# Bi-directional scan sums: from the fourth pair on, GpSimd adds the two pointwise products before TensorE sums, and the first weight splits are interleaved

A Trainium2 kernel in raw Bass, reviewed for correctness before it was run.

## The reference

~~~python
import numpy as np
import jax
import jax.numpy as jnp
def _softmax(x, axis=-1):
    return jax.nn.softmax(x, axis=axis)
def _gelu(x):
    return jax.nn.gelu(x, approximate=True)
def _silu(x):
    return jax.nn.silu(x)
def _sigmoid(x):
    return jax.nn.sigmoid(x)
def _layernorm(x, axis=-1, eps=1e-05):
    m = jnp.mean(x, axis=axis, keepdims=True)
    v = jnp.var(x, axis=axis, keepdims=True)
    return (x - m) / jnp.sqrt(v + eps)
def _scatter_add(tgt, idx, src, axis=0):
    return tgt.at[idx].add(src)
def _segment_sum(src, seg, n):
    return jax.ops.segment_sum(src, seg, n)
kernel_name = 'mk_adaln_ffn_d2_seqx_r8_ae5165'
def setup_inputs(seed: int=0):
    np.random.seed(seed)
    _w = jnp.asarray
    def _rec_inputs():
        import jax
        import jax.numpy as jnp
        _rk = jax.random.key(seed)
        x = -0.000125 + 0.9999 * jax.random.normal(jax.random.fold_in(_rk, 1), (4, 256, 256), jnp.float32)
        _lenS = 256 - jax.random.randint(jax.random.fold_in(_rk, 7), (4,), 0, max(1, 256 // 4) + 1, jnp.int32)
        _lenS2 = 256 - jax.random.randint(jax.random.fold_in(_rk, 8), (4,), 0, max(1, 256 // 4) + 1, jnp.int32)
        fside_BxSxS_0 = -1.52775e-05 + 0.999936 * jax.random.normal(jax.random.fold_in(_rk, 11), (4, 256, 256), jnp.float32)
        cond_512 = -5.03954e-05 + 1.00559 * jax.random.normal(jax.random.fold_in(_rk, 12), (4, 64), jnp.float32)
        return (x, fside_BxSxS_0, cond_512)
    x, fside_BxSxS_0, cond_512 = _rec_inputs()
    def _L0_cond_setup():
        import jax, jax.numpy as jnp
        from jax import lax
        import numpy as np
        B, T, C, TD = (8, 256, 256, 64)
        def _bi_wkv(r, k, v, w, u, time_emb):
            tf = jax.nn.sigmoid(jnp.sum(time_emb, axis=-1))[:, None, None]
            decay = jnp.exp(-jnp.exp(w.astype(jnp.float32)))[None, :] * (0.5 + 0.5 * tf[:, :, 0])
            kf = k.astype(jnp.float32)
            vf = v.astype(jnp.float32)
            ek = jnp.exp(jnp.minimum(kf, 30.0))
            ekv = ek * vf
            def step(carry, x):
                a, b = carry
                ekv_t, ek_t = x
                a = a * decay + ekv_t
                b = b * decay + ek_t
                return ((a, b), (a, b))
            ekv_t = jnp.swapaxes(ekv, 0, 1)
            ek_t = jnp.swapaxes(ek, 0, 1)
            init = (jnp.zeros_like(decay), jnp.zeros_like(decay))
            _, (nf, df) = lax.scan(step, init, (ekv_t, ek_t))
            _, (nb, db) = lax.scan(step, init, (ekv_t, ek_t), reverse=True)
            nf = jnp.swapaxes(nf, 0, 1)
            df = jnp.swapaxes(df, 0, 1)
            nb = jnp.swapaxes(nb, 0, 1)
            db = jnp.swapaxes(db, 0, 1)
            euk = jnp.exp(jnp.minimum(u.astype(jnp.float32)[None, None, :] + kf, 30.0))
            num = nf + nb - ekv + euk * vf
            den = df + db - ek + euk
            base = jax.nn.sigmoid(r.astype(jnp.float32)) * (num / jnp.maximum(den, 1e-08))
            out = base * (0.8 + 0.2 * tf)
            return out.astype(r.dtype)
        key = jax.random.key(seed)
        ks = jax.random.split(key, 6)
        return {'r': jax.random.normal(ks[0], (B, T, C), dtype=jnp.float32), 'k': jax.random.normal(ks[1], (B, T, C), dtype=jnp.float32), 'v': jax.random.normal(ks[2], (B, T, C), dtype=jnp.float32), 'w': jax.random.normal(ks[3], (C,), dtype=jnp.float32), 'u': jax.random.normal(ks[4], (C,), dtype=jnp.float32), 'time_emb': jax.random.normal(ks[5], (B, TD), dtype=jnp.float32)}
    _L0_cond_all = _L0_cond_setup()
    _L0_cond_in = {k: v for k, v in _L0_cond_all.items() if k in ('w', 'u')}
    del _L0_cond_all
    def _L0_ffn_setup():
        import jax, jax.numpy as jnp
        import numpy as np
        Q = 127.0
        def _round_ste(v):
            return v + jax.lax.stop_gradient(jnp.round(v) - v)
        def quantize_rowwise(x):
            absmax = jnp.max(jnp.abs(x), axis=1, keepdims=True)
            q = jnp.clip(_round_ste(x * (Q / absmax)), -Q, Q)
            return (q, absmax)
        def quantize_global(w):
            absmax = jnp.max(jnp.abs(w))
            q = jnp.clip(_round_ste(w * (Q / absmax)), -Q, Q)
            return (q, absmax)
        def int8_matmul_dequant_bias(a_q, b_q_t, state_a, state_b, bias):
            acc = jnp.matmul(a_q, b_q_t)
            return acc * (state_a * state_b / (Q * Q)) + bias
        key = jax.random.key(seed)
        k1, k2, k3, k4, k5 = jax.random.split(key, 5)
        B, S, D, H = (4, 256, 256, 1024)
        x = jax.random.normal(k1, (B, S, D), dtype=jnp.float32)
        W1 = jax.random.normal(k2, (H, D), dtype=jnp.float32) * (1.0 / np.sqrt(D))
        B1 = jax.random.normal(k3, (H,), dtype=jnp.float32) * 0.02
        W2 = jax.random.normal(k4, (D, H), dtype=jnp.float32) * (1.0 / np.sqrt(H))
        B2 = jax.random.normal(k5, (D,), dtype=jnp.float32) * 0.02
        return {'x': x, 'W1': W1, 'B1': B1, 'W2': W2, 'B2': B2}
    _L0_ffn_all = _L0_ffn_setup()
    _L0_ffn_in = {k: v for k, v in _L0_ffn_all.items() if k in ('W1', 'B1', 'W2', 'B2')}
    del _L0_ffn_all
    def _L1_cond_setup():
        import jax, jax.numpy as jnp
        from jax import lax
        import numpy as np
        B, T, C, TD = (8, 256, 256, 64)
        def _bi_wkv(r, k, v, w, u, time_emb):
            tf = jax.nn.sigmoid(jnp.sum(time_emb, axis=-1))[:, None, None]
            decay = jnp.exp(-jnp.exp(w.astype(jnp.float32)))[None, :] * (0.5 + 0.5 * tf[:, :, 0])
            kf = k.astype(jnp.float32)
            vf = v.astype(jnp.float32)
            ek = jnp.exp(jnp.minimum(kf, 30.0))
            ekv = ek * vf
            def step(carry, x):
                a, b = carry
                ekv_t, ek_t = x
                a = a * decay + ekv_t
                b = b * decay + ek_t
                return ((a, b), (a, b))
            ekv_t = jnp.swapaxes(ekv, 0, 1)
            ek_t = jnp.swapaxes(ek, 0, 1)
            init = (jnp.zeros_like(decay), jnp.zeros_like(decay))
            _, (nf, df) = lax.scan(step, init, (ekv_t, ek_t))
            _, (nb, db) = lax.scan(step, init, (ekv_t, ek_t), reverse=True)
            nf = jnp.swapaxes(nf, 0, 1)
            df = jnp.swapaxes(df, 0, 1)
            nb = jnp.swapaxes(nb, 0, 1)
            db = jnp.swapaxes(db, 0, 1)
            euk = jnp.exp(jnp.minimum(u.astype(jnp.float32)[None, None, :] + kf, 30.0))
            num = nf + nb - ekv + euk * vf
            den = df + db - ek + euk
            base = jax.nn.sigmoid(r.astype(jnp.float32)) * (num / jnp.maximum(den, 1e-08))
            out = base * (0.8 + 0.2 * tf)
            return out.astype(r.dtype)
        key = jax.random.key(seed)
        ks = jax.random.split(key, 6)
        return {'r': jax.random.normal(ks[0], (B, T, C), dtype=jnp.float32), 'k': jax.random.normal(ks[1], (B, T, C), dtype=jnp.float32), 'v': jax.random.normal(ks[2], (B, T, C), dtype=jnp.float32), 'w': jax.random.normal(ks[3], (C,), dtype=jnp.float32), 'u': jax.random.normal(ks[4], (C,), dtype=jnp.float32), 'time_emb': jax.random.normal(ks[5], (B, TD), dtype=jnp.float32)}
    _L1_cond_all = _L1_cond_setup()
    _L1_cond_in = {k: v for k, v in _L1_cond_all.items() if k in ('w', 'u')}
    del _L1_cond_all
    def _L1_ffn_setup():
        import jax, jax.numpy as jnp
        import numpy as np
        N_BLOCKS = 6
        DIM = 256
        HIDDEN = 4 * DIM
        LN_EPS = 1e-05
        W_SCALE = 0.02
        def _block(x, w1, b1, w2, b2):
            h = jax.nn.gelu(jnp.einsum('bsd,hd->bsh', x, w1) + b1, approximate=False)
            return jnp.einsum('bsh,dh->bsd', h, w2) + b2 + x
        def _layernorm(x, g, b):
            mu = jnp.mean(x, axis=-1, keepdims=True)
            var = jnp.mean(jnp.square(x - mu), axis=-1, keepdims=True)
            return (x - mu) * jax.lax.rsqrt(var + LN_EPS) * g + b
        key = jax.random.key(seed)
        ks = jax.random.split(key, 4)
        x = jax.random.normal(ks[0], (4, 256, DIM), dtype=jnp.float32)
        W1 = jax.random.normal(ks[1], (N_BLOCKS, HIDDEN, DIM), dtype=jnp.float32) * W_SCALE
        B1 = jnp.zeros((N_BLOCKS, HIDDEN), dtype=jnp.float32)
        W2 = jax.random.normal(ks[2], (N_BLOCKS, DIM, HIDDEN), dtype=jnp.float32) * W_SCALE
        B2 = jnp.zeros((N_BLOCKS, DIM), dtype=jnp.float32)
        LN_G = jnp.ones((N_BLOCKS - 1, DIM), dtype=jnp.float32)
        LN_B = jnp.zeros((N_BLOCKS - 1, DIM), dtype=jnp.float32)
        return {'x': x, 'W1': W1, 'B1': B1, 'W2': W2, 'B2': B2, 'LN_G': LN_G, 'LN_B': LN_B}
    _L1_ffn_all = _L1_ffn_setup()
    _L1_ffn_in = {k: v for k, v in _L1_ffn_all.items() if k in ('W1', 'B1', 'W2', 'B2', 'LN_G', 'LN_B')}
    del _L1_ffn_all
    return {'x': x, 'fside_BxSxS_0': fside_BxSxS_0, 'cond_512': cond_512, 'L0_cond_w': _L0_cond_in['w'], 'L0_cond_u': _L0_cond_in['u'], 'L0_ffn_W1': _L0_ffn_in['W1'], 'L0_ffn_B1': _L0_ffn_in['B1'], 'L0_ffn_W2': _L0_ffn_in['W2'], 'L0_ffn_B2': _L0_ffn_in['B2'], 'L1_cond_w': _L1_cond_in['w'], 'L1_cond_u': _L1_cond_in['u'], 'L1_ffn_W1': _L1_ffn_in['W1'], 'L1_ffn_B1': _L1_ffn_in['B1'], 'L1_ffn_W2': _L1_ffn_in['W2'], 'L1_ffn_B2': _L1_ffn_in['B2'], 'L1_ffn_LN_G': _L1_ffn_in['LN_G'], 'L1_ffn_LN_B': _L1_ffn_in['LN_B']}
def reference(x, fside_BxSxS_0, cond_512, L0_cond_w, L0_cond_u, L0_ffn_W1, L0_ffn_B1, L0_ffn_W2, L0_ffn_B2, L1_cond_w, L1_cond_u, L1_ffn_W1, L1_ffn_B1, L1_ffn_W2, L1_ffn_B2, L1_ffn_LN_G, L1_ffn_LN_B):
    import jax
    import jax.numpy as jnp
    def _L0_cond_ref(r, k, v, w, u, time_emb):
        import jax, jax.numpy as jnp
        from jax import lax
        import numpy as np
        B, T, C, TD = (8, 256, 256, 64)
        def _bi_wkv(r, k, v, w, u, time_emb):
            tf = jax.nn.sigmoid(jnp.sum(time_emb, axis=-1))[:, None, None]
            decay = jnp.exp(-jnp.exp(w.astype(jnp.float32)))[None, :] * (0.5 + 0.5 * tf[:, :, 0])
            kf = k.astype(jnp.float32)
            vf = v.astype(jnp.float32)
            ek = jnp.exp(jnp.minimum(kf, 30.0))
            ekv = ek * vf
            def step(carry, x):
                a, b = carry
                ekv_t, ek_t = x
                a = a * decay + ekv_t
                b = b * decay + ek_t
                return ((a, b), (a, b))
            ekv_t = jnp.swapaxes(ekv, 0, 1)
            ek_t = jnp.swapaxes(ek, 0, 1)
            init = (jnp.zeros_like(decay), jnp.zeros_like(decay))
            _, (nf, df) = lax.scan(step, init, (ekv_t, ek_t))
            _, (nb, db) = lax.scan(step, init, (ekv_t, ek_t), reverse=True)
            nf = jnp.swapaxes(nf, 0, 1)
            df = jnp.swapaxes(df, 0, 1)
            nb = jnp.swapaxes(nb, 0, 1)
            db = jnp.swapaxes(db, 0, 1)
            euk = jnp.exp(jnp.minimum(u.astype(jnp.float32)[None, None, :] + kf, 30.0))
            num = nf + nb - ekv + euk * vf
            den = df + db - ek + euk
            base = jax.nn.sigmoid(r.astype(jnp.float32)) * (num / jnp.maximum(den, 1e-08))
            out = base * (0.8 + 0.2 * tf)
            return out.astype(r.dtype)
        return _bi_wkv(r, k, v, w, u, time_emb)
    def _L0_ffn_ref(x, W1, B1, W2, B2):
        import jax, jax.numpy as jnp
        import numpy as np
        Q = 127.0
        def _round_ste(v):
            return v + jax.lax.stop_gradient(jnp.round(v) - v)
        def quantize_rowwise(x):
            absmax = jnp.max(jnp.abs(x), axis=1, keepdims=True)
            q = jnp.clip(_round_ste(x * (Q / absmax)), -Q, Q)
            return (q, absmax)
        def quantize_global(w):
            absmax = jnp.max(jnp.abs(w))
            q = jnp.clip(_round_ste(w * (Q / absmax)), -Q, Q)
            return (q, absmax)
        def int8_matmul_dequant_bias(a_q, b_q_t, state_a, state_b, bias):
            acc = jnp.matmul(a_q, b_q_t)
            return acc * (state_a * state_b / (Q * Q)) + bias
        X1 = x.reshape(-1, x.shape[-1])
        X1_q, sX1 = quantize_rowwise(X1)
        W1_q, sW1 = quantize_global(W1)
        X2_pre = int8_matmul_dequant_bias(X1_q, W1_q.T, sX1, sW1, B1)
        X2 = jax.nn.gelu(X2_pre, approximate=True)
        X2_q, sX2 = quantize_rowwise(X2)
        W2_q, sW2 = quantize_global(W2)
        out = int8_matmul_dequant_bias(X2_q, W2_q.T, sX2, sW2, B2)
        return out.reshape(*x.shape[:-1], -1)
    def _L1_cond_ref(r, k, v, w, u, time_emb):
        import jax, jax.numpy as jnp
        from jax import lax
        import numpy as np
        B, T, C, TD = (8, 256, 256, 64)
        def _bi_wkv(r, k, v, w, u, time_emb):
            tf = jax.nn.sigmoid(jnp.sum(time_emb, axis=-1))[:, None, None]
            decay = jnp.exp(-jnp.exp(w.astype(jnp.float32)))[None, :] * (0.5 + 0.5 * tf[:, :, 0])
            kf = k.astype(jnp.float32)
            vf = v.astype(jnp.float32)
            ek = jnp.exp(jnp.minimum(kf, 30.0))
            ekv = ek * vf
            def step(carry, x):
                a, b = carry
                ekv_t, ek_t = x
                a = a * decay + ekv_t
                b = b * decay + ek_t
                return ((a, b), (a, b))
            ekv_t = jnp.swapaxes(ekv, 0, 1)
            ek_t = jnp.swapaxes(ek, 0, 1)
            init = (jnp.zeros_like(decay), jnp.zeros_like(decay))
            _, (nf, df) = lax.scan(step, init, (ekv_t, ek_t))
            _, (nb, db) = lax.scan(step, init, (ekv_t, ek_t), reverse=True)
            nf = jnp.swapaxes(nf, 0, 1)
            df = jnp.swapaxes(df, 0, 1)
            nb = jnp.swapaxes(nb, 0, 1)
            db = jnp.swapaxes(db, 0, 1)
            euk = jnp.exp(jnp.minimum(u.astype(jnp.float32)[None, None, :] + kf, 30.0))
            num = nf + nb - ekv + euk * vf
            den = df + db - ek + euk
            base = jax.nn.sigmoid(r.astype(jnp.float32)) * (num / jnp.maximum(den, 1e-08))
            out = base * (0.8 + 0.2 * tf)
            return out.astype(r.dtype)
        return _bi_wkv(r, k, v, w, u, time_emb)
    def _L1_ffn_ref(x, W1, B1, W2, B2, LN_G, LN_B):
        import jax, jax.numpy as jnp
        import numpy as np
        N_BLOCKS = 6
        DIM = 256
        HIDDEN = 4 * DIM
        LN_EPS = 1e-05
        W_SCALE = 0.02
        def _block(x, w1, b1, w2, b2):
            h = jax.nn.gelu(jnp.einsum('bsd,hd->bsh', x, w1) + b1, approximate=False)
            return jnp.einsum('bsh,dh->bsd', h, w2) + b2 + x
        def _layernorm(x, g, b):
            mu = jnp.mean(x, axis=-1, keepdims=True)
            var = jnp.mean(jnp.square(x - mu), axis=-1, keepdims=True)
            return (x - mu) * jax.lax.rsqrt(var + LN_EPS) * g + b
        for i in range(N_BLOCKS):
            x = _block(x, W1[i], B1[i], W2[i], B2[i])
            if i < N_BLOCKS - 1:
                x = _layernorm(x, LN_G[i], LN_B[i])
        return x
    x = x + _L0_ffn_ref(_L0_cond_ref(x, fside_BxSxS_0, fside_BxSxS_0, L0_cond_w, L0_cond_u, cond_512), L0_ffn_W1, L0_ffn_B1, L0_ffn_W2, L0_ffn_B2)
    x = x + _L1_ffn_ref(_L1_cond_ref(x, fside_BxSxS_0, fside_BxSxS_0, L1_cond_w, L1_cond_u, cond_512), L1_ffn_W1, L1_ffn_B1, L1_ffn_W2, L1_ffn_B2, L1_ffn_LN_G, L1_ffn_LN_B)
    return x
_drawn_inputs = setup_inputs
def setup_inputs(seed=0):
    import zlib
    import numpy as np
    out = dict(_drawn_inputs(seed))
    spreads = {'L1_ffn_B1': (0.0, 0.1),
     'L1_ffn_B2': (0.0, 0.1),
     'L1_ffn_LN_G': (1.0, 0.2),
     'L1_ffn_LN_B': (0.0, 0.1)}
    factors = {'L0_ffn_B1': 5.576, 'L0_ffn_B2': 3.684}
    for name, (base, spread) in spreads.items():
        noise = np.random.default_rng([zlib.crc32(name.encode()), seed]).standard_normal(out[name].shape)
        drawn = base * np.exp(spread * noise) if base else spread * noise
        out[name] = jnp.asarray(drawn.astype(out[name].dtype))
    for name, factor in factors.items():
        out[name] = (out[name] * factor).astype(out[name].dtype)
    return out
~~~

## The kernel before

This version passed the check below.

Parts that the change does not touch are left out, as marked.

~~~python
from contextlib import ExitStack
import concourse.bass as bass
from concourse import mybir
F32 = mybir.dt.float32
F32R = mybir.dt.float32r
BF16 = mybir.dt.bfloat16
I16 = mybir.dt.int16
I32 = mybir.dt.int32
ALU = mybir.AluOpType
ACT = mybir.ActivationFunctionType
AX_X = mybir.AxisListType.X
RMAX = bass.bass_isa.ReduceOp.max
P = 128
BATCH, T, C = 4, 256, 256
TD = 64
HID = 1024
NBLK = 6
CK = C // P
HK = HID // P
GROUPS = 2
GT = BATCH * T // GROUPS
GTT = GT // P
BTT = T // P
BPG = BATCH // GROUPS
Q = 127.0
LN_EPS = 1e-5
EXP_MAX = 30.0
DEN_MIN = 1e-8
RSQRT_SEED = 0x5F3759DF
NEWTON = 3
X_AT = 5
A, B = 0, 1
COL_W = 0
COL_U = COL_W + 2 * CK
COL_G = COL_U + 2 * CK
COL_BT = COL_G + (NBLK - 1) * CK
COL_B1 = COL_BT + (NBLK - 1) * CK
NCOL = COL_B1 + NBLK * HK
def build(nc, x_tok, k_ch, w01, w02, w1, w2, cols_d, cond, b01, b02, ln_g, ln_b, b2, out):
    with ExitStack() as ctx:
        def sem(name):
            return ctx.enter_context(nc.semaphore(name))
        arena_bytes = nc.sbuf_top - nc.sbuf_base - 32
        arena = ctx.enter_context(nc.sbuf_tensor("arena", [P, arena_bytes // 4], F32))
        base = (nc.sbuf_base - arena_bytes + 31) // 32 * 32
        KB = 1024
        class Region:
            def __init__(self, start, size):
                self.at, self.end = start, start + size
            def put(self, name, shape, dt):
                n = {F32: 4, F32R: 4, I32: 4, BF16: 2, I16: 2}[dt]
                for d in shape[1:]:
                    n *= d
                t = nc.alloc_sbuf_tensor_at(name, shape, dt, offset=self.at)
                self.at += (n + 31) // 32 * 32
                assert self.at <= self.end, (name, self.at - self.end)
                return t
        main = Region(base, arena_bytes - 32)
        w1s, w2s, h_hi, h_lo, xt_hi, xt_lo = [], [], [], [], [], []
        w1s.append(main.put("w1s0", [P, CK, 2, HID], F32R))
        w2s.append(main.put("w2s0", [P, HK, 2, C], F32R))
        w1s1_at = main.at
        w1s.append(main.put("w1s1", [P, CK, 2, HID], F32R))
        w2s1_at = main.at
        w2s.append(main.put("w2s1", [P, HK, 2, C], F32R))
        h_at = []
        for g in range(GROUPS):
            h_at.append(main.at)
            h_hi.append(main.put(f"h_hi{g}", [P, HK, GT], F32R))
            h_lo.append(main.put(f"h_lo{g}", [P, HK, GT], F32R))
        xt_at = []
        for g in range(GROUPS):
            xt_at.append(main.at)
            xt_hi.append(main.put(f"xt_hi{g}", [P, CK, GT], F32R))
            xt_lo.append(main.put(f"xt_lo{g}", [P, CK, GT], F32R))
        xres = [main.put(f"xres{g}", [P, GTT, C], F32) for g in range(GROUPS)]
        xn = [main.put(f"xn{g}", [P, GTT, C], F32) for g in range(GROUPS)]
        stage = main.put("stage", [P, 2, HID], F32)
        gs_at = main.at
        gs = main.put("gs", [P, 4, GT], F32)
        xf = main.put("xf", [P, CK, GT], F32)
# ... lines 82 to 95 left out
        r = Region(w1s1_at, 16 * KB)
        nf, nb, df, db = (r.put(name, [P, 2, CK, T], F32) for name in ("nf", "nb", "df", "db"))
        r = Region(w2s1_at, 16 * KB)
        th0 = r.put("th0", [P, BATCH * BTT, C], F32)
# ... lines 100 to 107 left out
        ek = r.put("ek", [P, BATCH, CK, T], F32)
        eu = [r.put(f"eu{l}", [P, BATCH, CK, T], F32) for l in range(2)]
        pre, q16, qb, q2t, th1 = [], [], [], [], []
        for g in range(GROUPS):
# ... lines 112 to 130 left out
        at = [0]
        def cut(n):
            at[0] += n
            return small[:, at[0] - n:at[0]]
        ecol = cut(2 * CK)
        csum, tf, tfac, ofac = cut(BATCH), cut(BATCH), cut(BATCH), cut(BATCH)
        decay = cut(2 * BATCH * CK)
        wmax, wmaxa = cut(2), cut(2)
        wrec, wsc, winv = cut(2), cut(2), cut(2)
        amx, arx, asx, asi = ([cut(GTT) for g in range(GROUPS)] for _ in range(4))
        amh, arh, ash = ([cut(GTT) for g in range(GROUPS)] for _ in range(3))
        def dcol(l, b, c):
            n = (l * BATCH + b) * CK + c
            return decay[:, n:n + 1]
        def col(at, n):
            return cols[:, at + n:at + n + 1]
        def banks(name, n):
            return nc.alloc_psum_tensor(name, [P, n, GT], F32)
        psh = banks("psh", 4)
        psy = banks("psy", 2)
        pst = banks("pst", CK)
        def before(g, i):
            if g == A:
                return (B, i - 2) if i >= 2 else (A, i - 1)
            return (A, i + 1) if i + 1 < NBLK else (B, i - 1)
        def before_y(g, i):
            if (g, i) == (A, NBLK - 1):
                return B, i - 1
            if (g, i) == (B, NBLK - 2):
                return B, i - 1
            return before(g, i) if (g, i) != (B, NBLK - 1) else (A, i)
        def qxt_psum(n):
            return pst[:, n].bitcast(BF16)[:, 0:CK * T].rearrange("p (c t) -> p c t", c=CK)
        def hidden0_bank(g, t):
            return 0 if g == A else 2 * (t % 2)
        def q2t_psum(n):
            return pst[:, n].bitcast(BF16).rearrange("p (k n) -> p k n", k=HK)
        def sems(name, n=GROUPS):
            return [sem(f"{name}{m}") for m in range(n)]
        k_in = sems("k_loaded", BATCH)
        cols_in, cond_in, x_in, w01_in, w02_in = sem("cols_loaded"), sem("cond_loaded"), sem("x_loaded"), sem("w01_loaded"), sem("w02_loaded")
        b01_in, b02_in, lng_in, lnb_in, b2_in = sem("b01_loaded"), sem("b02_loaded"), sem("lng_loaded"), sem("lnb_loaded"), sem("b2_loaded")
        w_in = sems("stage_loaded", 2)
        denmin_ready = sem("denmin_ready")
        ident0, ident_ready = sem("ident_zeroed"), sem("ident_ready")
        vstep = sem("vector_step")
        w_exp, w_exp2, c_exp = sem("w_exp"), sem("decay_exp"), sem("cond_exp")
        cond_sum, decay_ready = sem("cond_sum"), sem("decay_ready")
        kmin0_ready, kmin_ready, exp_ready = sem("first_args_ready"), sem("args_ready"), sem("exp_ready")
        ekv_ready, q_ready, mq_ready = sem("ekv_ready"), sem("q_ready"), sem("mq_ready")
        scans_done, den_ps, num_ps, den_taken = sem("scans_done"), sem("den_psum"), sem("num_psum"), sem("den_taken")
        seed_step, r0_ready, ratio_ready = sem("seed_step"), sem("r0_ready"), sem("ratio_ready")
        tanh0_ready, tanh1_ready = sem("tanh0_ready"), sem("tanh1_ready")
        wmax_part, wmax_all, wrec_ready, w0i_ready, w0q_ready = sem("wmax_part"), sem("wmax_all"), sem("wrec_ready"), sem("w0i_ready"), sem("w0q_ready")
        xb2_ready, bres_ready = sem("x_plus_bias_ready"), sem("bres_ready")
        qx_ready, qxt_ps, qxt_ready = sem("qx_ready"), sem("qxt_psum"), sem("qxt_ready")
        hid0_ps, gelu0_ready = sem("hid0_psum"), sem("gelu0_ready")
        arh_ready, q16_ready, q2_ready, q2t_ps, q2t_ready = sem("arh_ready"), sem("q16_ready"), sem("q2_ready"), sem("q2t_psum"), sem("q2t_ready")
        y0_ps, x1_ready = sem("y0_psum"), sem("x1_ready")
        hid_ready, g_ready = sems("hid_ready"), sems("gelu_ready")
        hhi_even, hhi_odd, hlo_ready = sems("hhi_even"), sems("hhi_odd"), sems("hlo_ready")
        y_ready, y_added, y_taken, ln_step = sems("y_ready"), sems("y_added"), sems("y_taken"), sems("ln_step")
        xn_ready, rstep, res_ready = sems("xn_ready"), sems("residual_step"), sems("res_ready")
        xt_ps, xf_ready, xhi_ready, xlo_ready = sems("xt_psum"), sems("xf_ready"), sems("xhi_ready"), sems("xlo_ready")
        w1hi_ready, w2hi_ready, wlo_ready = sem("w1hi_ready"), sem("w2hi_ready"), sem("wlo_ready")
        out_done = sem("out_done")
        LN_STEPS = 2 * GTT + 3 + 3 * NEWTON
        def w_parts(i, j):
            if j < CK:
                return w1s[i % 2][:, j, 0], w1s[i % 2][:, j, 1], stage[:, j % 2]
            k = slice(HK // 2 * (j - CK), HK // 2 * (j - CK + 1))
            return w2s[i % 2][:, k, 0], w2s[i % 2][:, k, 1], stage[:, j % 2].rearrange("p (k n) -> p k n", n=C)
        PAIRS = 2 * BATCH
        def sums_bank(n):
            return 0 if n == 1 else 2
        def mq(n):
            return mq0[:, n % 2] if n < BATCH else kt[:, n - BATCH]
        block = ctx.enter_context(nc.Block())
        @block.sync
        def _(sp):
            for b in range(BATCH):
                sp.dma_start(kt[:, b], k_ch[b].rearrange("(c p) t -> p c t", p=P)).then_inc(k_in[b], 16)
                if b == 1:
                    sp.dma_start(w0raw[:, 0], w01).then_inc(w01_in, 16)
                    sp.dma_start(w0raw[:, 1], w02).then_inc(w02_in, 16)
            for i in range(NBLK):
                for j in range(4):
                    n = 4 * i + j
                    if n == 8:
                        sp.wait_ge(hid0_ps, BATCH * BTT)
                        sp.dma_start(lng[:], ln_g.partition_broadcast(P)).then_inc(lng_in, 16)
                    if n >= 2:
                        sp.wait_ge(wlo_ready, n - 1)
                    src = w1[i, :, j] if j < CK else w2[i, :, j - CK]
                    sp.dma_start(stage[:, j % 2], src).then_inc(w_in[j % 2], 16)
            for g in range(GROUPS):
                for t in range(GTT):
                    sp.wait_ge(y_taken[g], (NBLK - 1) * GTT + t + 1)
                    n = g * GTT + t
                    sp.dma_start(out[n * P:(n + 1) * P, :], xn[g][:, t]).then_inc(out_done, 16)
            sp.wait_ge(out_done, 16 * GROUPS * GTT)
        @block.gpsimd
        def _(pool):
            def arguments(b):
                pool.wait_ge(k_in[b], 16)
                nc.gpsimd.tensor_scalar(ek[:, b], kt[:, b], EXP_MAX, None, ALU.min).then_inc(kmin_ready, 1)
                for l in range(2):
                    for c in range(CK):
                        ins = nc.gpsimd.tensor_scalar(eu[l][:, b, c], kt[:, b, c], col(COL_U, l * CK + c), EXP_MAX,
                                                      ALU.add, ALU.min)
                    ins.then_inc(kmin_ready, 1)
            def products(n):
                l, b = divmod(n, BATCH)
                if l == 0:
                    pool.wait_ge(exp_ready, 3 * b + 1)
                    nc.gpsimd.tensor_tensor(ekv[:, b], ek[:, b], kt[:, b], ALU.mult).then_inc(ekv_ready, 1)
                pool.wait_ge(exp_ready, 3 * b + 2 + l)
                nc.gpsimd.tensor_tensor(eu[l][:, b], eu[l][:, b], ek[:, b], ALU.subtract).then_inc(q_ready, 1)
                if 2 <= n < BATCH:
                    pool.wait_ge(num_ps, n - 1)
                pool.wait_ge(q_ready, n + 1)
                nc.gpsimd.tensor_tensor(mq(n), eu[l][:, b], kt[:, b], ALU.mult).then_inc(mq_ready, 1)
            def add_bias(g):
                pool.wait_ge(tanh0_ready, (g + 1) * BPG)
                for n in range(g * GTT, (g + 1) * GTT):
                    nc.gpsimd.tensor_tensor(xt1[:, n], xt1[:, n], b02b[:], ALU.add).then_inc(xb2_ready, 1)
            def w_low(i, j):
                n = 4 * i + j
                hi, lo, raw = w_parts(i, j)
                if j < CK:
                    pool.wait_ge(w1hi_ready, 2 * i + j + 1)
                else:
                    pool.wait_ge(w_in[j % 2], 16 * (2 * i + j // 2 + 1))
                    if i >= 2 and j == CK:
                        pool.wait_ge(y_ready[B], (i - 1) * GTT)
                    if i == 1 and j == CK:
                        pool.wait_ge(x1_ready, BATCH * BTT)
                    nc.gpsimd.tensor_copy(hi, raw).then_inc(w2hi_ready, 1)
                    pool.wait_ge(w2hi_ready, 2 * i + j - CK + 1)
                nc.gpsimd.tensor_tensor(lo, raw, hi.bitcast(F32), ALU.subtract).then_inc(wlo_ready, 1)
            def residual(g, d):
                if d == 0:
                    for t in range(GTT):
                        pool.wait_ge(xn_ready[g], t + 1)
                        nc.gpsimd.tensor_tensor(xres[g][:, t], xn[g][:, t], bres[:, 0], ALU.add).then_inc(res_ready[g], 1)
                    return
                n0 = (d - 1) * GTT
                if d == 1:
                    pool.wait_ge(lng_in, 16)
                for t in range(GTT):
                    pool.wait_ge(xn_ready[g], d * GTT + t + 1)
                    nc.gpsimd.tensor_tensor(xres[g][:, t], xn[g][:, t], lng[:, d - 1], ALU.mult).then_inc(rstep[g], 1)
                for t in range(GTT):
                    pool.wait_ge(rstep[g], n0 + t + 1)
                    nc.gpsimd.tensor_tensor(xres[g][:, t], xres[g][:, t], bres[:, d], ALU.add)\
                        .then_inc(res_ready[g] if d < NBLK - 1 else rstep[g], 1)
                if d == NBLK - 1:
                    for t in range(GTT):
                        pool.wait_ge(rstep[g], n0 + GTT + t + 1)
                        nc.gpsimd.tensor_tensor(xres[g][:, t], xres[g][:, t], xt1[:, g * GTT + t], ALU.add)\
                            .then_inc(res_ready[g], 1)
            for m in (ident, identb):
                nc.gpsimd.memset(m[:], 0.0).then_inc(ident0, 1)
            pool.wait_ge(ident0, 2)
            for m in (ident, identb):
                nc.gpsimd.affine_select(out=m[:], in_=m[:], compare_op=ALU.not_equal, fill=1.0, base=0,
                                        pattern=[[-1, P]], channel_multiplier=1).then_inc(ident_ready, 1)
            products(0)
            products(1)
            arguments(BATCH - 1)
            pool.wait_ge(wmax_part, 2)
            nc.gpsimd.partition_all_reduce(wmaxa, wmax, P, RMAX).then_inc(wmax_all, 1)
            pool.wait_ge(b02_in, 16)
            for n in range(2, PAIRS):
                if n == BATCH:
                    add_bias(A)
                products(n)
            for j in range(4):
                w_low(0, j)
            add_bias(B)
            pool.wait_ge(b2_in, 16)
            pool.wait_ge(lnb_in, 16)
            nc.gpsimd.tensor_tensor(bres[:, 1:NBLK], bres[:, 1:NBLK], lnb[:], ALU.add).then_inc(bres_ready, 1)
            pool.wait_ge(bres_ready, 1)
            residual(A, 0)
            w_low(1, 0)
            w_low(1, 1)
            residual(A, 1)
            residual(B, 0)
            for s in range(1, NBLK + 1):
                if s >= 2:
                    residual(B, s - 1)
                if s < NBLK:
                    w_low(s, 2)
                    w_low(s, 3)
                if s + 1 < NBLK:
                    w_low(s + 1, 0)
                    w_low(s + 1, 1)
                    residual(A, s + 1)
        @block.scalar
        def _(act):
            act.dma_start(cols[:], cols_d).then_inc(cols_in, 16)
            act.dma_start(condb[:], cond.partition_broadcast(P)).then_inc(cond_in, 16)
            act.dma_start(xt1[:], x_tok.rearrange("(n p) c -> p n c", p=P)).then_inc(x_in, 16)
            act.dma_start(b01r[:], b01.rearrange("(a n) -> a n", a=1)).then_inc(b01_in, 16)
            act.dma_start(b02b[:], b02.partition_broadcast(P)).then_inc(b02_in, 16)
            act.dma_start(bres[:], b2.partition_broadcast(P)).then_inc(b2_in, 16)
            act.dma_start(lnb[:], ln_b.partition_broadcast(P)).then_inc(lnb_in, 16)
            def exps(b):
                for n, m in enumerate((ek, eu[0], eu[1])):
                    if b < BATCH - 1:
                        act.wait_ge(kmin0_ready, 3 * b + n + 1)
                    else:
                        act.wait_ge(kmin_ready, n + 1)
                    nc.scalar.activation(m[:, b], m[:, b], ACT.Exp).then_inc(exp_ready, 1)
            def w0_integers(m):
                act.wait_ge(wrec_ready, 1)
                nc.scalar.activation(w0i[:, m], w0raw[:, m], ACT.Copy, scale=wrec[:, m:m + 1]).then_inc(w0i_ready, 1)
            def tanh0(g):
                for b in range(BPG * g, BPG * (g + 1)):
                    ts = slice(b * BTT, (b + 1) * BTT)
                    nc.scalar.activation(th0[:, ts], xt1[:, ts], ACT.Tanh, scale=0.5).then_inc(tanh0_ready, 1)
            def seed(n):
                l, b = divmod(n, BATCH)
                r = eu[l][:, b].rearrange("p c t -> p (c t)")
                act.wait_ge(den_ps, n + 1)
                act.wait_ge(mq_ready, n + 1)
                nc.scalar.activation(r, psh[:, sums_bank(n) + 1], ACT.Relu, bias=denmin[:, 0:1]).then_inc(seed_step, 1)
                act.wait_ge(seed_step, 2 * n + 1)
                nc.scalar.activation(r, r, ACT.Ln, bias=denmin[:, 1:2]).then_inc(seed_step, 1)
                act.wait_ge(seed_step, 2 * n + 2)
                nc.scalar.activation(r, r, ACT.Exp, scale=-1.0).then_inc(r0_ready, 1)
            def w_high(i, j):
                act.wait_ge(w_in[j % 2], 16 * (2 * i + j // 2 + 1))
                if i == 1 and j == 0:
                    act.wait_ge(ratio_ready, PAIRS)
                if i >= 2 and j == 0:
                    act.wait_ge(hid_ready[B], (i - 1) * HK)
                hi, _, raw = w_parts(i, j)
                nc.scalar.copy(hi, raw).then_inc(w1hi_ready, 1)
            def gelu(g, i, m):
                act.wait_ge(hid_ready[g], i * HK + m + 1)
                if m >= 4:
                    act.wait_ge(hlo_ready[g], i * HK + m - 3)
                else:
                    pg, pi = before(g, i)
                    if pi >= 0:
# ... lines 378 to 385 left out
            def x_full(g, d):
                for c in range(CK):
# ... lines 388 to 391 left out
                    if d == 0:
                        nc.scalar.copy(xf[:, c], pst[:, c]).then_inc(xf_ready[g], 1)
                    else:
                        nc.scalar.activation(xf[:, c], pst[:, c], ACT.Identity,
                                             bias=col(COL_BT, (d - 1) * CK + c),
# ... lines 397 to 455 left out
            for t in range(GTT):
# ... lines 457 to 464 left out
                if t < 2:
                    w_high(0, t)
            seed(PAIRS - 1)
            turned(A, GTT - 1)
            tanh1(A)
# ... lines 470 to 502 left out
        def _(dve):
# ... lines 504 to 508 left out
            def scans(n):
                l, b = divmod(n, BATCH)
                if l == 0:
                    dve.wait_ge(exp_ready, 3 * b + 1)
                    dve.wait_ge(ekv_ready, b + 1)
                if n >= 2:
                    dve.wait_ge(num_ps, n - 1)
                for c in range(CK):
                    d = dcol(l, b, c).to_broadcast([P, T])
                    e, v = ek[:, b, c], ekv[:, b, c]
                    nc.vector.tensor_tensor_scan(nf[:, n % 2, c], d, v, 0.0, ALU.mult, ALU.add)
                    nc.vector.tensor_tensor_scan(df[:, n % 2, c], d, e, 0.0, ALU.mult, ALU.add)
                    nc.vector.tensor_tensor_scan(nb[:, n % 2, c, ::-1], d, v[:, ::-1], 0.0, ALU.mult, ALU.add)
                    ins = nc.vector.tensor_tensor_scan(db[:, n % 2, c, ::-1], d, e[:, ::-1], 0.0, ALU.mult, ALU.add)
                ins.then_inc(scans_done, 1)
            def make_ratio(n):
                l, b = divmod(n, BATCH)
                g, ts = b // BPG, slice(b % BPG * BTT, (b % BPG + 1) * BTT)
                dst = (xres, xn)[l][g][:, ts].rearrange("p t c -> p (t c)")
                dve.wait_ge(r0_ready, n + 1)
                r = eu[l][:, b].rearrange("p c t -> p (c t)")
                p = sums_bank(n)
                num, den = psh[:, p], psh[:, p + 1]
                nc.vector.scalar_tensor_tensor(dst, den, DEN_MIN, r, ALU.max, ALU.mult).then_inc(den_taken, 1)
                dve.wait_ge(den_taken, n + 1)
                step(nc.vector.scalar_tensor_tensor(dst, dst, 2.0, r, ALU.subtract, ALU.mult))
                dve.wait_ge(num_ps, n + 1)
                nc.vector.scalar_tensor_tensor(dst, num, ofac[:, b:b + 1], dst, ALU.mult, ALU.mult).then_inc(ratio_ready, 1)
            def arguments(b):
                dve.wait_ge(k_in[b], 16)
# ... lines 539 to 541 left out
                for l in range(2):
                    for c in range(CK):
                        ins = nc.vector.tensor_scalar(eu[l][:, b, c], kt[:, b, c], col(COL_U, l * CK + c), EXP_MAX, ALU.add, ALU.min)
                    ins.then_inc(kmin0_ready, 1)
            nc.vector.memset(denmin[:, 0:1], -DEN_MIN).then_inc(denmin_ready, 1)
            nc.vector.memset(denmin[:, 1:2], DEN_MIN).then_inc(denmin_ready, 1)
            arguments(0)
            dve.wait_ge(cond_in, 16)
            nc.vector.tensor_reduce(csum, condb[:], AX_X, ALU.add).then_inc(cond_sum, 1)
            arguments(1)
            dve.wait_ge(c_exp, 1)
            step(nc.vector.tensor_scalar(tf, tf, 1.0, None, ALU.add))
            step(nc.vector.reciprocal(tf, tf))
            nc.vector.tensor_scalar(ofac, tf, -0.1, -0.4, ALU.mult, ALU.add)
            step(nc.vector.tensor_scalar(tfac, tf, 0.5, 0.5, ALU.mult, ALU.add))
            dve.wait_ge(w_exp2, 1)
            for b in range(BATCH):
# ... lines 559 to 568 left out
            def gate_and_quantise(b):
                g, bb = divmod(b, BPG)
                dve.wait_ge(tanh0_ready, b + 1)
                dve.wait_ge(ratio_ready, b + 1)
# ... lines 573 to 575 left out
                tg = slice(b * BTT, (b + 1) * BTT)
                step(nc.vector.scalar_tensor_tensor(xres[g][:, ts], th0[:, tg], 1.0, xres[g][:, ts], ALU.add, ALU.mult))
                step(nc.vector.tensor_reduce(amx[g][:, ts], xres[g][:, ts], AX_X, ALU.max, apply_absolute_value=True))
                step(nc.vector.reciprocal(arx[g][:, ts], amx[g][:, ts]))
# ... lines 580 to 599 left out
            def x1(g, t):
# ... lines 601 to 604 left out
                nc.vector.scalar_tensor_tensor(xt1[:, n], psy[:, t % 2, 0:C], ash[g][:, t:t + 1], xt1[:, n],
                                               ALU.mult, ALU.add).then_inc(x1_ready, 1)
            def gate1(g, t):
                dve.wait_ge(tanh1_ready, g * GTT + t + 1)
                nc.vector.scalar_tensor_tensor(xn[g][:, t], th1[g][:, t], 1.0, xn[g][:, t],
                                               ALU.add, ALU.mult).then_inc(xn_ready[g], 1)
            def x_low(g, d):
                for c in range(CK):
# ... lines 613 to 615 left out
            def h_parts(g, i, m):
                if m % 2:
# ... lines 618 to 621 left out
                    dve.wait_ge(hhi_odd[g], i * HK // 2 + m // 2 + 1)
                else:
                    dve.wait_ge(hhi_even[g], i * HK // 2 + m // 2 + 1)
                nc.vector.tensor_tensor(h_lo[g][:, m], gs[:, m % 4], h_hi[g][:, m].bitcast(F32),
                                        ALU.subtract).then_inc(hlo_ready[g], 1)
            def y_add(g, i, t):
                dve.wait_ge(y_ready[g], i * GTT + t + 1)
                dve.wait_ge(res_ready[g], i * GTT + t + 1)
                if t == 0:
                    dve.wait_ge(xt_ps[g], CK * (i + 1))
                nc.vector.tensor_tensor(xn[g][:, t], psy[:, t % 2, 0:C], xres[g][:, t], ALU.add).then_inc(y_added[g], 1)
                dve.wait_ge(y_added[g], i * GTT + t + 1)
                nc.vector.tensor_tensor(xn[g][:, t], psy[:, t % 2, C:2 * C], xn[g][:, t], ALU.add).then_inc(y_taken[g], 1)
            def y_stats(g, i, t):
                dve.wait_ge(y_taken[g], i * GTT + t + 1)
# ... lines 637 to 640 left out
            def newton(g, i, part):
# ... lines 642 to 645 left out
                if part == 0:
                    dve.wait_ge(ln_step[g], n)
                    then(1, nc.vector.tensor_scalar(ve[:], mv[g][:, :, 1], LN_EPS, None, ALU.add))
                    then(2, nc.vector.tensor_scalar(sh[:], ve[:].bitcast(I32), 1, None, ALU.logical_shift_right))
                    then(3, nc.vector.tensor_scalar(rstd[:].bitcast(I32), sh[:], -1.0, float(RSQRT_SEED), ALU.mult, ALU.add))
                for r in range(1) if part == 0 else range(1, NEWTON):
                    then(4 + 3 * r, nc.vector.scalar_tensor_tensor(nt[:], rstd[:], -0.5, rstd[:], ALU.mult, ALU.mult))
                    then(5 + 3 * r, nc.vector.tensor_tensor(nt[:], nt[:], ve[:], ALU.mult))
                    then(6 + 3 * r, nc.vector.scalar_tensor_tensor(rstd[:], nt[:], 1.5, rstd[:], ALU.add, ALU.mult))
            def x_hat(g):
                for t in range(GTT):
# ... lines 657 to 685 left out
            x1(A, GTT - 2)
            make_ratio(PAIRS - 1)
            gate_and_quantise(BPG)
            x1(A, GTT - 1)
# ... lines 690 to 707 left out
                x1(B, t)
            x_low(A, 1)
            for t in range(GTT):
                gate1(B, t)
            for s in range(1, NBLK):
                if s >= 2:
                    newton(B, s - 2, 0)
                    newton(B, s - 2, 1)
                    x_hat(B)
                for m in range(X_AT):
                    h_parts(A, s, m)
                x_low(B, s - 1)
                for m in range(X_AT, HK):
                    h_parts(A, s, m)
                for m in range(HK):
                    h_parts(B, s - 1, m)
                if s + 1 < NBLK:
                    for t in range(GTT):
                        y_add(A, s, t)
                        y_stats(A, s, t)
                    newton(A, s, 0)
                    y_add(B, s - 1, 0)
                    newton(A, s, 1)
                    x_hat(A)
                    y_stats(B, s - 1, 0)
                    y_add(B, s - 1, 1)
                    y_stats(B, s - 1, 1)
                    x_low(A, s + 1)
                    for t in range(2, GTT):
                        y_add(B, s - 1, t)
                        y_stats(B, s - 1, t)
            for t in range(GTT):
                y_add(B, NBLK - 2, t)
                y_stats(B, NBLK - 2, t)
            newton(B, NBLK - 2, 0)
            y_add(A, NBLK - 1, 0)
            newton(B, NBLK - 2, 1)
            x_hat(B)
            y_add(A, NBLK - 1, 1)
            y_add(A, NBLK - 1, 2)
            x_low(B, NBLK - 1)
            y_add(A, NBLK - 1, 3)
            for m in range(HK):
                h_parts(B, NBLK - 1, m)
            for t in range(GTT):
                y_add(B, NBLK - 1, t)
        @block.tensor
        def _(pe):
            def sum_scans(n):
                l, b = divmod(n, BATCH)
                pe.wait_ge(scans_done, n + 1)
                pe.wait_ge(mq_ready, n + 1)
                for bank, parts, done in ((sums_bank(n) + 1, (df[:, n % 2], db[:, n % 2], eu[l][:, b]), den_ps),
                                          (sums_bank(n), (nf[:, n % 2], nb[:, n % 2], mq(n)), num_ps)):
                    if n >= 2:
                        pe.wait_ge(den_taken if done is den_ps else ratio_ready, 1 if n == 2 else n)
                    for t in range(BTT):
                        for c in range(CK):
                            for m, part in enumerate(parts):
                                mm = nc.tensor.matmul(psh[:, bank, t * C + c * P:t * C + (c + 1) * P],
                                                      part[:, c, t * P:(t + 1) * P], ident[:],
                                                      start=(m == 0), stop=(m == 2))
                    mm.then_inc(done, 1)
            def turn_quantised(g):
                for b in range(BPG * g, BPG * (g + 1)):
                    bb = b - BPG * g
                    pe.wait_ge(qx_ready, b + 1)
                    if g == B:
                        pe.wait_ge(xf_ready[A], CK)
                        pe.wait_ge(x1_ready, GTT)
                    for c in range(CK):
                        for t in range(BTT):
                            nc.tensor.transpose(qxt_psum(bb)[:, c, t * P:(t + 1) * P],
                                                qxb[:, bb * BTT + t, c * P:(c + 1) * P], identb[:])
                    for t in range(BTT):
                        mm = nc.tensor.transpose(psy[0:1, bb, t * P:(t + 1) * P],
                                                 asi[g][:, bb * BTT + t:bb * BTT + t + 1], ident[:])
                    mm.then_inc(qxt_ps, 1)
            def hidden0(g, t):
                n = g * GTT + t
                if n == 0:
                    pe.wait_ge(w0q_ready, 1)
                    pe.wait_ge(b01_in, 16)
                    pe.wait_ge(ratio_ready, 2)
                if n == GTT:
                    pe.wait_ge(g_ready[A], HK)
                if t % BTT == 0:
                    pe.wait_ge(qxt_ready, BPG * g + t // BTT + 1)
                before0 = 1 if g == A else 2
                if t >= before0:
                    pe.wait_ge(gelu0_ready, n + 1 - before0)
                for hh in range(2):
                    bank, cols_ = psh[:, hidden0_bank(g, t) + hh], slice(hh * GT, (hh + 1) * GT)
                    for c in range(CK):
                        nc.tensor.matmul(bank, qxt[:, c, t * P:(t + 1) * P], w0q[:, c, cols_], start=(c == 0), stop=False)
                    mm = nc.tensor.matmul(bank, row[:, t * P:(t + 1) * P], b01r[:, cols_], start=False, stop=True)
                mm.then_inc(hid0_ps, 1)
            def turn_hidden(g, t):
                n = g * GTT + t
                pe.wait_ge(q2_ready, n + 1)
                if t >= 2:
                    pe.wait_ge(q2t_ready, n - 1)
                else:
                    pe.wait_ge(qxt_ready, BPG * (g + 1))
                for k in range(HK):
                    mm = nc.tensor.transpose(q2t_psum(t % 2)[:, k], qb[g][:, t % 2, k * P:(k + 1) * P], identb[:])
                mm.then_inc(q2t_ps, 1)
            def output0(g, t):
                n = g * GTT + t
                pe.wait_ge(q2t_ready, n + 1)
                if n == 0:
                    pe.wait_ge(w0q_ready, 2)
# ... lines 820 to 826 left out
            def mm1(g, i, ms):
                for m in ms:
# ... lines 829 to 831 left out
                    if m >= 4:
                        pe.wait_ge(g_ready[g], i * HK + m - 3)
                    else:
                        pg, pi = before(g, i)
                        if (g, i) == (A, 1):
# ... lines 837 to 841 left out
                    for c in range(CK):
                        for part, x in ((0, xt_hi), (0, xt_lo), (1, xt_hi)):
                            mm = nc.tensor.matmul(psh[:, m % 4], w1s[i % 2][:, c, part, m * P:(m + 1) * P], x[g][:, c],
                                                  start=(c == 0 and part == 0 and x is xt_hi),
                                                  stop=(c == CK - 1 and part == 1))
                    mm.then_inc(hid_ready[g], 1)
            def mm2(g, i, ts):
                for t in ts:
# ... lines 850 to 855 left out
                    elif (g, i) == (A, 1):
                        pe.wait_ge(x1_ready, BATCH * BTT)
                    else:
                        pg, pi = before_y(g, i)
                        pe.wait_ge(y_taken[pg], pi * GTT + t + 3)
# ... lines 861 to 885 left out
            for t in range(GTT):
# ... lines 887 to 891 left out
                if t >= 1:
                    turn_hidden(A, t - 1)
            sum_scans(PAIRS - 1)
            output0(A, GTT - 2)
            turn_hidden(A, GTT - 1)
# ... lines 897 to 925 left out
def kernel(x, fside_BxSxS_0, cond_512, L0_cond_w, L0_cond_u, L0_ffn_W1, L0_ffn_B1, L0_ffn_W2, L0_ffn_B2,
# ... lines 927 to 930 left out
    def columns(a):
        a = np.asarray(a)
        return np.moveaxis(a.reshape(-1, P), 0, 1)
    def tiles(a):
        return np.moveaxis(a.reshape(a.shape[0] // P, P, a.shape[1]), 0, 1)
    x, k = np.asarray(x), np.asarray(fside_BxSxS_0)
    w1, w2 = np.asarray(L1_ffn_W1), np.asarray(L1_ffn_W2)
# ... lines 938 to 952 left out
    args = [nc.dram_tensor(name, a.shape, mybir.dt.from_np(a.dtype), kind="ExternalInput").ap()
            for name, a in arrays.items()]
    out = nc.dram_tensor("out_dram", (BATCH * T, C), F32, kind="ExternalOutput").ap()
    build(nc, *args, out)
    result = run_bass_kernel_spmd(nc, [arrays], core_ids=[0])
    return result.results[0]["out_dram"].reshape(BATCH, T, C)
~~~

## The change

From pair 3 on, the pointwise terms `eu` and `mq(n)` are added on GpSimd into the backward sums `db` and `nb`. TensorE then sums and turns two operands per output block instead of three, which shortens `sum_scans` where it competes with the layer-0 FFN matmuls. A new semaphore, `added_ready`, hands over the denominator and the numerator separately. The first weight splits `w_low(0, j)` move between the later pairs, so that GpSimd does useful work while it would otherwise wait for scans.

~~~diff
--- before.py
+++ after.py
@@ -27,8 +27,9 @@
 EXP_MAX = 30.0
 DEN_MIN = 1e-8
 RSQRT_SEED = 0x5F3759DF
 NEWTON = 3
+ADDED_FROM = 3
 X_AT = 5
 A, B = 0, 1
 COL_W = 0
 COL_U = COL_W + 2 * CK
@@ -177,8 +178,9 @@
         w_exp, w_exp2, c_exp = sem("w_exp"), sem("decay_exp"), sem("cond_exp")
         cond_sum, decay_ready = sem("cond_sum"), sem("decay_ready")
         kmin0_ready, kmin_ready, exp_ready = sem("first_args_ready"), sem("args_ready"), sem("exp_ready")
         ekv_ready, q_ready, mq_ready = sem("ekv_ready"), sem("q_ready"), sem("mq_ready")
+        added_ready = sem("added_ready")
         scans_done, den_ps, num_ps, den_taken = sem("scans_done"), sem("den_psum"), sem("num_psum"), sem("den_taken")
         seed_step, r0_ready, ratio_ready = sem("seed_step"), sem("r0_ready"), sem("ratio_ready")
         tanh0_ready, tanh1_ready = sem("tanh0_ready"), sem("tanh1_ready")
         wmax_part, wmax_all, wrec_ready, w0i_ready, w0q_ready = sem("wmax_part"), sem("wmax_all"), sem("wrec_ready"), sem("w0i_ready"), sem("w0q_ready")
@@ -202,8 +204,10 @@
             return w2s[i % 2][:, k, 0], w2s[i % 2][:, k, 1], stage[:, j % 2].rearrange("p (k n) -> p k n", n=C)
         PAIRS = 2 * BATCH
         def sums_bank(n):
             return 0 if n == 1 else 2
+        def added(n):
+            return n >= ADDED_FROM
         def mq(n):
             return mq0[:, n % 2] if n < BATCH else kt[:, n - BATCH]
         block = ctx.enter_context(nc.Block())
         @block.sync
@@ -245,12 +249,20 @@
                     pool.wait_ge(exp_ready, 3 * b + 1)
                     nc.gpsimd.tensor_tensor(ekv[:, b], ek[:, b], kt[:, b], ALU.mult).then_inc(ekv_ready, 1)
                 pool.wait_ge(exp_ready, 3 * b + 2 + l)
                 nc.gpsimd.tensor_tensor(eu[l][:, b], eu[l][:, b], ek[:, b], ALU.subtract).then_inc(q_ready, 1)
-                if 2 <= n < BATCH:
-                    pool.wait_ge(num_ps, n - 1)
+                if n == 2:
+                    pool.wait_ge(num_ps, 1)
+                if n == ADDED_FROM:
+                    pool.wait_ge(num_ps, 2)
                 pool.wait_ge(q_ready, n + 1)
                 nc.gpsimd.tensor_tensor(mq(n), eu[l][:, b], kt[:, b], ALU.mult).then_inc(mq_ready, 1)
+            def add_products(n):
+                l, b = divmod(n, BATCH)
+                pool.wait_ge(mq_ready, n + 1)
+                pool.wait_ge(scans_done, n + 1)
+                nc.gpsimd.tensor_tensor(db[:, n % 2], db[:, n % 2], eu[l][:, b], ALU.add).then_inc(added_ready, 1)
+                nc.gpsimd.tensor_tensor(nb[:, n % 2], nb[:, n % 2], mq(n), ALU.add).then_inc(added_ready, 1)
             def add_bias(g):
                 pool.wait_ge(tanh0_ready, (g + 1) * BPG)
                 for n in range(g * GTT, (g + 1) * GTT):
                     nc.gpsimd.tensor_tensor(xt1[:, n], xt1[:, n], b02b[:], ALU.add).then_inc(xb2_ready, 1)
@@ -300,14 +312,18 @@
             arguments(BATCH - 1)
             pool.wait_ge(wmax_part, 2)
             nc.gpsimd.partition_all_reduce(wmaxa, wmax, P, RMAX).then_inc(wmax_all, 1)
             pool.wait_ge(b02_in, 16)
-            for n in range(2, PAIRS):
-                if n == BATCH:
-                    add_bias(A)
+            products(2)
+            products(3)
+            add_products(3)
+            add_bias(A)
+            for n in range(BATCH, PAIRS):
                 products(n)
-            for j in range(4):
-                w_low(0, j)
+                add_products(n)
+                if n >= BATCH + 1:
+                    w_low(0, n - BATCH - 1)
+            w_low(0, 3)
             add_bias(B)
             pool.wait_ge(b2_in, 16)
             pool.wait_ge(lnb_in, 16)
             nc.gpsimd.tensor_tensor(bres[:, 1:NBLK], bres[:, 1:NBLK], lnb[:], ALU.add).then_inc(bres_ready, 1)
@@ -754,20 +770,26 @@
         @block.tensor
         def _(pe):
             def sum_scans(n):
                 l, b = divmod(n, BATCH)
-                pe.wait_ge(scans_done, n + 1)
-                pe.wait_ge(mq_ready, n + 1)
-                for bank, parts, done in ((sums_bank(n) + 1, (df[:, n % 2], db[:, n % 2], eu[l][:, b]), den_ps),
-                                          (sums_bank(n), (nf[:, n % 2], nb[:, n % 2], mq(n)), num_ps)):
+                if added(n):
+                    k = 2 * (n - ADDED_FROM)
+                    den, num = (df[:, n % 2], db[:, n % 2]), (nf[:, n % 2], nb[:, n % 2])
+                else:
+                    pe.wait_ge(scans_done, n + 1)
+                    pe.wait_ge(mq_ready, n + 1)
+                    den, num = (df[:, n % 2], db[:, n % 2], eu[l][:, b]), (nf[:, n % 2], nb[:, n % 2], mq(n))
+                for bank, parts, done in ((sums_bank(n) + 1, den, den_ps), (sums_bank(n), num, num_ps)):
+                    if added(n):
+                        pe.wait_ge(added_ready, k + (1 if done is den_ps else 2))
                     if n >= 2:
                         pe.wait_ge(den_taken if done is den_ps else ratio_ready, 1 if n == 2 else n)
                     for t in range(BTT):
                         for c in range(CK):
                             for m, part in enumerate(parts):
                                 mm = nc.tensor.matmul(psh[:, bank, t * C + c * P:t * C + (c + 1) * P],
                                                       part[:, c, t * P:(t + 1) * P], ident[:],
-                                                      start=(m == 0), stop=(m == 2))
+                                                      start=(m == 0), stop=(m == len(parts) - 1))
                     mm.then_inc(done, 1)
             def turn_quantised(g):
                 for b in range(BPG * g, BPG * (g + 1)):
                     bb = b - BPG * g
~~~

## The check

The check is the build for the chip, then a run in the instruction-level simulator with its race detector on. The run must end, and the outputs must be finite and agree with the reference within bounds. The ways it can end:

A. it passes
B. a data race: two accesses to the same memory (SBUF, PSUM or DRAM) that nothing orders, a PSUM bank conflict among them
C. a semaphore race: a wait that different increments can meet, or an increment or clear that is not ordered with a wait and can change what the wait sees
D. deadlock or hang: instructions wait on each other for ever, whether the build finds the cycle, the simulator stops, or the run times out
E. NaN or inf turns up in an output or on the way
F. wrong values: finite, but they differ from the reference by more than the check allows
G. a read of memory that was never written or still holds another tile's data, or an access out of bounds
H. the build refuses the kernel: no space, an operand or instruction that the hardware rules do not allow, or a check of the builder such as low-precision accumulation
I. the chip stops the program with an error

## The review, before the run

**`db`/`nb` as read-modify-write buffers (highest risk).** DVE `scans(n)` writes slot `n % 2`, Pool adds into it, and TensorE reads it.
- Pool starts after `pool.wait_ge(scans_done, n + 1)`. That increment sits on the last scan of the pair.
- TensorE waits `added_ready` at `k + 1` for the denominator and `k + 2` for the numerator.
- Slot reuse: `scans(n)` waits `num_ps >= n - 1`, so pair n-2 has been read. The numerator matmuls read it only after both Pool adds, so neither an add nor a matmul can meet the next scan.
- `df` and `nf` no longer have a direct TensorE wait on `scans_done`. The order runs DVE to Pool to TensorE. Existing code already relies on such chains: `w_low` reads `raw` after `w1hi_ready` alone.

**Counts of `added_ready`.** Pool is the only incrementer, two per pair. Pair 3 gives 1 and 2, pair 4 gives 3 and 4, and pair 7 gives 9 and 10. TensorE waits 1/2, 3/4, up to 9/10, in the order in which Pool emits the adds.

**`eu[l][:, b]`.** ACT `seed(n)` overwrites it. It waits `den_ps >= n + 1`, which follows `added_ready k + 1`, which follows the Pool read. The `mq` multiply that also reads `eu` is covered by `act.wait_ge(mq_ready, n + 1)`.

**`mq0` and `kt`.** The two new `if` lines give the old values: pair 2 waits `num_ps` 1 and pair 3 waits 2. From pair 4 on, `mq(n)` is `kt[:, n - BATCH]`, as before. `add_products` waits `mq_ready >= n + 1`, so the Pool-to-Pool read goes through a semaphore. `q_ready` was already waited for.

**Aliased memory.** `nf/nb/df/db` lie over `w1s1`. `w_high(1, 0)` waits `ratio_ready >= PAIRS`, which follows all adds and matmuls. `w1s0`, written earlier by the moved `w_low(0, 0)`, has no recorded offset for aliasing, and ACT already writes its high halves with no extra wait.

**PSUM.** Each 128-column block finishes its group before the next `start`. `stop=(m == len(parts) - 1)` fits both lengths. The bank waits on `den_taken` and `ratio_ready` are unchanged.

**Deadlock (deserves the least trust, since the main loops are partly omitted).** New edges: Pool work after `add_products(n)` now depends on `scans(n)`, and `products(6)` and `products(7)` sit behind `w1hi_ready` 1 and 2.
- By their own waits, scans 4 to 7 need Pool only through TensorE's sum two pairs earlier. `scans(3)` also needs `ekv_ready` 4, issued before `add_products(3)`.
- `add_bias(A)` now waits for `scans(3)`. Its product feeds `x1(A, ...)`, whose printed calls sit late beside `make_ratio(PAIRS - 1)`, so it should not precede `scans(3)`.
- `w_high(0, t)` runs in ACT's loop for t = 0 and 1. Since `seed(PAIRS - 1)` follows the loop, the four trips most likely carry seeds 3 to 6, so trips 0 and 1 need at most pairs 3 and 4. Pool has added pair 5 before `w_low(0, 0)` and pair 6 before `w_low(0, 1)`.
- Stage loads: SP load 2 waits `wlo_ready` 1 and load 3 waits 2. Both come before `w_low(0, 2)` and `w_low(0, 3)` need them.
- `add_bias(B)` follows pair 7, but `x1(B, t)` comes after `make_ratio(PAIRS - 1)`.

**Shapes, dtypes, build.** All operands of the adds are fp32 `[P, CK, T]` in SBUF. The Trainium skill's PSUM page bars GpSimd from PSUM, and no PSUM operand appears here. One more semaphore leaves roughly a hundred in use, under the 256 on the core, of which some are reserved.

**Numerics.** `df + (db + (eu - ek))` only regroups fp32 terms, and `db` already contains `ek`. At most a rare layer-0 rounding step flips.

A 89%, B 3%, C 1%, D 4%, E 0.5%, F 1.5%, G 0.5%, H 0.5%, I 0%.
Forecast: A.

## The result

The version passed the check.

## Which parts matter

Each of these was run through the same check:

- the change without its part at lines 758 to 769 (from `pe.wait_ge(scans_done, n + 1)`) of the kernel before: failed with a data race ("RaceCondition: Single-core race (core 0) / READ(db_85) without proper synchronization with prior op WRITE(db_85) which is Pool instruction #30, but this READ is only synchronized with Pool instructions through #29. / Prior Instruction I-238 :  PL TensorTensor wait:S[scans_done]>=4 out=[dt.float32@db_85_set+512:[[1024, 128], [1, 512]]] in=[dt.float32@db_85_set+512:[[1024, 128], [1, 512]], dt.float32@eu0_94_set+1536:[[2048, 128], [1, 512]]] op=AluOpType.add  update:S[added_ready]++1")

## Why

**The handover of `db` and `nb`.** From pair 3 on, three engines use one slot. DVE writes the scan, Pool adds into it in place, and TensorE reads the sum.

Pool starts each add after `pool.wait_ge(mq_ready, n + 1)` and `pool.wait_ge(scans_done, n + 1)`. TensorE then waits `pe.wait_ge(added_ready, k + (1 if done is den_ps else 2))`.

With `k = 2 * (n - ADDED_FROM)` the waits are 1 and 2 for pair 3, up to 9 and 10 for pair 7. Only Pool raises `added_ready`, `db` first and `nb` second, so each wait is first met by the intended add.

The run with a part left out decides this place. There TensorE kept the old waits on `scans_done` and `mq_ready`, and the detector reported that the read of `db_85` "is only synchronized with Pool instructions through #29", while the add is Pool instruction #30.

The report can be placed by its operands. `eu0_94_set+1536` is 3 × 512, so b = 3. `db_85_set+512` is slot 1, and the wait is `S[scans_done]>=4`. That is pair 3, the first one for which `added(n)` holds. In Pool's order the `mq` multiply of pair 3 comes directly before this add, so `mq_ready` reaches that multiply and no further.

Wherever TensorE read after the adds, the left-out version would also have counted the `eu` term twice, in `db` and as a third operand, and `mq(n)` likewise. The reported failure is the race, so whether its values were wrong is not shown.

**The dropped direct wait on `scans_done`.** TensorE still reads `df` and `nf`, which Pool never touches. The order runs through Pool: scan, `scans_done`, add, `added_ready`, matmul. The full version passed with the race detector on.

**Reuse of the slot.** `scans(n)` waits `dve.wait_ge(num_ps, n - 1)`, which is raised after the numerator of pair n-2. The denominator matmuls of that pair come earlier on the same engine. From pair 3 on, the add into `db` precedes the denominator matmuls and the add into `nb` precedes the numerator matmuls.

**`eu` and `mq`.** `seed(n)` overwrites `eu[l][:, b]` after `act.wait_ge(den_ps, n + 1)`. That follows `added_ready` at k + 1, hence the Pool add that reads `eu`. The split wait on `num_ps` gives 1 for pair 2 and 2 for pair 3, as the old expression `n - 1` did.

**Order on Pool.** `w_low(0, 0)` now stands before `products(6)`, and `w_low(0, 1)` before `products(7)`. They wait for `w1hi_ready` 1 and 2, which ACT raises in `w_high(0, t)`. So ACT must reach the first call without needing pair 6 or 7, and the second without needing pair 7. The surrounding ACT lines are left out, and here only the finished run shows that no cycle exists.

**PSUM and numerics.** `stop=(m == len(parts) - 1)` closes groups of two and of three operands, and each 128-column block ends before the next one starts. The sum becomes `df + (db + (eu - ek))`, a regrouping in fp32, and the outputs stayed within bounds.

**Not settled.** Waiting for k + 1 for the numerator too would, by the code, let TensorE read `nb` during the second add; not run. Omitting the Pool reordering or the new `num_ps` lines is also not run.

## On a chip

The pass covers the build and the simulator with its race detector; no run on a chip is shown. The Trainium skill's GPSIMD page says that consecutive Pool instructions are no barrier between its cores; by the code, the new adds work within each partition and also wait on `mq_ready` before they read `eu` and `mq(n)`. Whether the added GpSimd work, which shares SBUF ports with VectorE, saves time rests on nothing shown.

## The review in hindsight

The forecast was right. The deciding step was to treat `db` and `nb` as buffers modified in place and to count `added_ready` against its waits: "Pair 3 gives 1 and 2, pair 4 gives 3 and 4, and pair 7 gives 9 and 10." The run without the TensorE part confirms that this handover is needed, and it fails at pair 3, the first pair that the count covers.

The review also named the chain DVE to Pool to TensorE as what replaces the direct `scans_done` wait for `df` and `nf`, which agrees with the pass.

Its weakest step was the deadlock argument, where "the four trips most likely carry seeds 3 to 6" was inferred and not read. Those lines are left out, the review said that the loops are partly omitted, and it kept 4% there. The pass closes that point, not the argument. The stage-load line was sound: loads 2 and 3 wait `wlo_ready` 1 and 2, and both increments precede `w_low(0, 2)` in Pool's order.

## What to carry to other kernels

When an engine begins to modify a buffer in place between its producer and its consumer, move the consumer's wait to the modifier's increment; a wait on an earlier instruction of the same engine does not cover the later one, as the race on `db_85` shows. If two results of one compute engine share one semaphore, write out the increments in issue order and check each wait against them for the first and the last trip. Where a direct wait on the first producer goes away, find the chain that replaces it for every operand, including those that the new step does not touch.
